# A change to a kernel

A Trainium2 kernel in raw Bass for eight cores. Each change is traced through the code before it is run; then its result is given, and at the end why.

## The inputs

From the reference program:

~~~python
kernel_name = 'mk_seq_postln_d1_jaxref_2048_8da6fa'
~~~

The reference program's inputs, by name, type and shape, before any split over the cores:

~~~text
L0_attn_x: float32 [8, 4096, 2048]
L0_attn_wq: float32 [2048, 2048]
L0_attn_wk: float32 [2048, 2048]
L0_attn_wv: float32 [2048, 2048]
L0_attn_wu: float32 [2048, 2048]
L0_attn_wo: float32 [2048, 2048]
L0_ffn_sim_matrix: float32 [2048, 16]
L0_ffn_gates: float32 [16]
L0_ffn_q_proj: float32 [16, 2048, 128]
L0_ffn_k_proj: float32 [16, 2048, 128]
L0_ffn_v_proj: float32 [16, 2048, 128]
L0_ffn_o_proj: float32 [16, 128, 2048]
~~~

## The kernel

This version passes the check below. Parts that the changes do not touch are left out, as marked.

~~~python
import contextlib
import math
import numpy as np
import ml_dtypes
import concourse.bass as bass
import concourse.mybir as mybir
from concourse.bass_utils import run_bass_kernel_spmd
F32 = mybir.dt.float32
BF16 = mybir.dt.bfloat16
AF = mybir.ActivationFunctionType
ALU = mybir.AluOpType
AX = mybir.AxisListType
L = 4096
D = 2048
NCH = 16
NH = 16
E = 16
NT = 32
ISC = 1.0 / math.sqrt(128.0)
# ... lines 20 to 22 left out
def build_program():
# ... lines 24 to 30 left out
    oproj_h = nc.dram_tensor("oprojh", [128, E, D], F32,
# ... lines 32 to 41 left out
    y32_s = nc.dram_tensor("y32_s", [D, L], F32, kind="Internal").ap()
    w3_s = nc.dram_tensor("w3_s", [80, L], BF16, kind="Internal").ap()
    identb_h = nc.inline_tensor(np.eye(128, dtype=ml_dtypes.bfloat16),
                                "c_identb").ap()
    identf_h = nc.inline_tensor(np.eye(128, dtype=np.float32),
                                "c_identf").ap()
    causal_np = np.where(np.arange(128)[:, None] >= np.arange(128)[None, :],
                         0.0, NEG).astype(ml_dtypes.bfloat16)
    causal_h = nc.inline_tensor(causal_np, "c_causal").ap()
    selg_np = np.zeros((128, E), dtype=np.float32)
    for h in range(128):
# ... lines 53 to 58 stand in the diff
        np.broadcast_to(np.array([1e-5], np.float32), (128, 1)).copy(),
        "c_cv").ap()
    sel3_np = np.zeros((80, E, 128), dtype=ml_dtypes.bfloat16)
    for h in range(E):
        for part in range(3):
            sel3_np[32 * part + h, h, :] = 1.0
    sel3_h = nc.inline_tensor(sel3_np.reshape(80, E * 128), "c_sel3").ap()
    A = contextlib.ExitStack()
    with A:
        sem = lambda n: A.enter_context(nc.semaphore(n))
        A.enter_context(nc.sbuf_tensor("fence", [128, 106000], BF16))
        top = [16512]
        def at(name, shape, dt=F32, off=None):
            size = 4 if dt == F32 else 2
            for n in shape[1:]:
                size *= n
            size = (size + 31) // 32 * 32
            if off is None:
                off = top[0]
            top[0] = off + size
            return nc.alloc_sbuf_tensor_at(name, shape, dt, offset=off)
# ... lines 80 to 82 left out
        ones128 = at("ones128", [128, 128], BF16)
        onesf = at("onesf", [128, 1])
# ... lines 85 to 92 stand in the diff
        negcs = at("negcs", [1, E])
        sigG = at("sigG", [1, E])
        sigbc = at("sigbc", [128, E])
        wrt = at("wrt", [128, NT, E])
        rt16_off = top[0]
        rt16 = at("rt16", [128, 5, 64])
        simsq = at("simsq", [128, NCH, E], off=rt16_off)
        top[0] = rt16_off + 1280
        rtc = at("rtc", [128, 12])
        rtk = at("rtk", [128, 4, 4])
        ar0_off = top[0]
        mid_off = ar0_off + 65536
        ar1_off = mid_off + 32768
        hi_off = ar1_off + 65536
# ... lines 107 to 111 left out
        arena0 = at("arena0", [128, NCH, D], BF16, off=ar0_off)
# ... lines 113 to 117 left out
        osb = at("osb", [128, 8, 512], off=hi_off)
# ... lines 119 to 123 left out
        assert top[0] <= top_off - 4096
        ou_0 = at("ou_0", [128, NCH, 512], BF16, off=mid_off)
        abuf = at("abuf", [128, 20, 512])
        xs = at("xs", [128, 4, 512])
# ... lines 128 to 135 stand in the diff
        rs1 = at("rs1", [128, 512])
        r128 = at("r128", [128, 512])
# ... lines 138 to 143 stand in the diff
        qfm = at("qfm", [128, L], BF16)
        kfm = at("kfm", [128, L], BF16)
        qacc = at("qacc", [128, 16, 128], off=mid_off)
        ybf_1 = at("ybf_1", [128, NCH, 256], BF16, off=hi_off)
        ybf_2 = at("ybf_2", [128, NCH, 256], BF16)
# ... lines 149 to 163 stand in the diff
        waoT_1 = at("waoT_1", [128, E, 512], BF16, off=hi_off)
# ... lines 165 to 170 left out
        sel3 = at("sel3", [80, E, 128], BF16)
        assert top[0] <= top_off
        with nc.psum_tensor("p0a", [1, 16], F32) as p0a, \
                nc.psum_tensor("p0b", [128, 16], F32) as p0b, \
                nc.psum_tensor("p0c", [128, 16], F32) as p0c:
            pass
        with nc.psum_tensor("pKV", [128, 1024], F32) as pKV, \
                nc.psum_tensor("pP", [128, 3, 1024], F32) as pP:
            pass
        with nc.psum_tensor("pN", [128, 2, 512], F32) as pN, \
                nc.psum_tensor("pQU", [128, 4, 512], F32) as pQU, \
# ... lines 182 to 187 stand in the diff
                nc.psum_tensor("pW", [128, 4, 512], F32) as pW, \
                nc.psum_tensor("pS1", [128, 512], F32) as pS1, \
                nc.psum_tensor("pS2", [128, 512], F32) as pS2:
            pass
        with nc.psum_tensor("pE0", [128, 1024], F32) as pE0, \
                nc.psum_tensor("pE1", [128, 1024], F32) as pE1, \
                nc.psum_tensor("pE2", [128, 1024], F32) as pE2, \
                nc.psum_tensor("pT3", [128, 512], BF16) as pT3:
            pass
        pPE = [pE1, pE2, pE0]
        with nc.psum_tensor("pAO", [128, 512], F32) as pAO, \
                nc.psum_tensor("pL", [128, 512], F32) as pL, \
                nc.psum_tensor("pO2", [128, 2, 512], F32) as pO2, \
                nc.psum_tensor("pSS", [128, 512], F32) as pSS, \
                nc.psum_tensor("pM", [128, 512], F32) as pM, \
                nc.psum_tensor("pS", [128, 2, 512], F32) as pS:
            pass
        def load_arena(e, arena, src, done):
            for g in range(4):
                e.dma_start(arena[:, 4 * g:4 * g + 4, :],
                            fmap(src)[:, 4 * g:4 * g + 4, :]
                            ).then_inc(done, 16)
        s_const = sem("consts_loaded")
        s_p0v = sem("setup_vector_step")
        s_p0s = sem("setup_scalar_step")
# ... lines 213 to 219 stand in the diff
                    (o1x128[:], o1x128_h[:]), (constv[:], cv_h[:]),
                    (identb[:], identb_h[:]), (identf[:], identf_h[:]),
                    (causal[:], causal_h[:])]:
# ... lines 223 to 231 stand in the diff
            e.tensor_scalar(sigG[:], sigG[:], 1.0, None,
# ... lines 233 to 243 left out
            e.tensor_tensor(
                simn[:, :, 0:16], simn[:, :, 0:16],
                simbc[:].rearrange("p (o b) -> p o b", o=1)
                .broadcast_to([128, NCH, E]), ALU.mult).then_inc(s_p0v, 1)
            e.wait_ge(s_p0p, 4)
            e.tensor_scalar(negcs[:], p0a[:], -1.0 / D, None,
                            ALU.mult).then_inc(s_p0v, 1)
# ... lines 251 to 253 left out
            e.tensor_tensor(
                simn[:, :, 0:16], simn[:, :, 0:16],
                simbc[:].rearrange("p (o b) -> p o b", o=1)
# ... lines 257 to 263 stand in the diff
            e.activation(simbc[0:1, :], p0a[:], AF.Sqrt).then_inc(s_p0s, 1)
        def pe_setup(e):
            e.wait_ge(s_p0v, 2)
            for j in range(NCH):
                mm = e.matmul(p0a[:], onesf[:], simsq[:, j, :],
                              start=(j == 0), stop=(j == NCH - 1))
            mm.then_inc(s_p0p, 1)
# ... lines 271 to 276 left out
            for j in range(NCH):
                mm = e.matmul(p0a[:], onesf[:], simn[:, j, 0:16],
                              start=(j == 0), stop=(j == NCH - 1))
            mm.then_inc(s_p0p, 1)
# ... lines 281 to 321 left out
        def po_kv(e):
            def load_x(q):
# ... lines 324 to 326 left out
                for g in range(4):
                    e.dma_start(xb[:, q % 2, 4 * g:4 * g + 4, :],
# ... lines 329 to 335 stand in the diff
                            ).then_inc(s_kx[g], 16)
# ... lines 337 to 383 left out
        def pe_kv(e):
# ... lines 385 to 391 left out
            def project(kind, G, j0, j1):
# ... lines 393 to 395 left out
                for j in range(j0, j1):
                    for nn in range(2):
                        mm = e.matmul(
# ... lines 399 to 402 left out
                if j1 == NCH:
                    mm.then_inc(s_kp if kind == "K" else s_vp, 1)
            def kv(G):
# ... lines 406 to 409 left out
                for h in range(8):
                    hs = slice(h * 128, (h + 1) * 128)
                    mm = e.matmul(pKV[:, hs], ktm[:, G % 3, hs],
# ... lines 413 to 415 left out
                                  skip_group_check=True)
                mm.then_inc(s_kvmm, 1)
# ... lines 418 to 440 left out
        def ac_kv(e):
            def cast_kv(p):
                e.wait_ge(s_kvmm, 32 * p + 32)
                e.activation(
                    KVb[:, 8 * p:8 * p + 8, :].rearrange("p a b -> p (a b)"),
                    pKV[:], AF.Copy).then_inc(s_kvb, 1)
            for G in range(64):
# ... lines 448 to 452 left out
                e.activation(ktm[:, G % 3, :], pP[:, use_of["K", G] % 3, :],
                             AF.Relu, scale=ISC).then_inc(s_kev, 1)
# ... lines 455 to 473 left out
        def pe_qu(e):
# ... lines 475 to 491 left out
            for hc in range(16):
# ... lines 493 to 499 left out
                for grp in range(16):
# ... lines 501 to 516 left out
                    mm.then_inc(s_q if grp < 8 else s_u, 1)
        def ac_qu(e):
            def relu(hc, s):
# ... lines 520 to 523 left out
                e.activation(qsb[:, s % 2, :],
                             pQU[:, (16 * hc + s) % 4, :], AF.Relu,
                             scale=ISC).then_inc(s_qev, 1)
            def square(hc, s):
                x = 8 * hc + s
                e.wait_ge(s_o, x + 1)
                if x >= 2:
                    e.wait_ge(s_n, x - 1)
                e.activation(osq[:, s % 2, :], pO[:, s % 2, :],
                             AF.Square).then_inc(s_osq, 1)
            def inverse(hc, s):
                x = 8 * hc + s
                e.wait_ge(s_iv, x + 1)
                e.activation(inv[:, s % 2, :], inv[:, s % 2, :],
                             AF.Ln).then_inc(s_inv, 1)
                e.wait_ge(s_inv, 2 * x + 1)
                e.activation(inv[:, s % 2, :], inv[:, s % 2, :], AF.Exp,
                             scale=-0.5).then_inc(s_inv, 1)
# ... lines 542 to 560 left out
        def ve_qu(e):
# ... lines 562 to 567 left out
            def scale(hc, s):
                x = 8 * hc + s
                e.wait_ge(s_inv, 2 * x + 2)
                e.tensor_tensor(osb[:, s, :], pO[:, s % 2, :],
                                inv[:, s % 2, :],
                                ALU.mult).then_inc(s_vb, 1)
# ... lines 574 to 603 left out
        s_oul = [sem(f"ou_loaded{i}") for i in range(2)]
# ... lines 605 to 612 stand in the diff
        s_rt = sem("rstd_step")
# ... lines 614 to 622 left out
        s_wts = sem("w_rows_stored")
# ... lines 624 to 727 left out
            store_w(7)
# ... lines 729 to 744 stand in the diff
                            simn[:, s - 3 + g, :],
                            abuf[:, (n - 3 + g) % 20, :],
# ... lines 747 to 756 stand in the diff
                             start=True, stop=True)
                for u in range(4):
                    us = slice(u * 128, (u + 1) * 128)
                    mm = e.matmul(pX[:, u, 16:17], vb1[0:1, us],
                                  onesf[0:1, :], start=True, stop=True)
                mm.then_inc(s_tt, 1)
            def wtrans(p):
                e.wait_ge(s_vu, NVU * p + 27)
                for u in range(4):
                    mm = e.transpose(pXw[:, u * 128:(u + 1) * 128],
                                     wrt[:, 4 * p + u, :], identf[:])
                mm.then_inc(s_wtp, 1)
            e.wait_ge(s_wo, 64)
            for c in range(8):
                e.wait_ge(s_oul[c % 2], 16 * (c // 2) + 16)
                for k in range(16):
# ... lines 773 to 775 left out
                    elif n == 0:
                        e.wait_ge(s_vb, 128)
                        e.wait_ge(s_uev, 128)
                    for j in range(NCH):
                        mm = e.matmul(
                            pW[:, n % 4, :],
# ... lines 782 to 787 stand in the diff
                    if c > 0 and k == 3:
                        ltrans(c - 1)
# ... lines 790 to 819 stand in the diff
                e.activation(rs1[:], rs1[:], AF.Exp,
                             scale=-0.5).then_inc(s_rt, 1)
            def tokens(p):
                e.wait_ge(s_vu, NVU * p + 2)
                e.activation(rtk[:, 2, :], rtk[:, 0, :], AF.Ln,
                             bias=constv[:, 0:1]).then_inc(s_tk, 1)
                e.activation(rtk[:, 3, :], rtk[:, 1, :], AF.Ln,
                             scale=float(D)).then_inc(s_tk, 1)
                e.wait_ge(s_tk, 4 * p + 2)
                e.activation(rtk[:, 2, :], rtk[:, 2, :], AF.Exp,
                             scale=-0.5).then_inc(s_tk, 1)
                e.activation(rtk[:, 3, :], rtk[:, 3, :], AF.Exp,
                             scale=0.5).then_inc(s_tk, 1)
# ... lines 833 to 835 left out
                             AF.Exp).then_inc(s_ex, 1)
# ... lines 837 to 847 stand in the diff
                        elif k == 6:
                            rexp(c - 1)
            for m in range(56, 64):
                p = m % 8
                e.wait_ge(s_ln, 2 * m + 2)
                e.dma_start(
                    fmap(y32_s)[:, 2 * p:2 * p + 2, 7 * 512:8 * 512],
                    abuf[:, (2 * m) % 20:(2 * m) % 20 + 2, :]
                ).then_inc(s_yst[m // 2 % 5], 16)
        def ve_wo(e):
            def add_res(n):
# ... lines 859 to 864 left out
                e.tensor_tensor(abuf[:, n % 20, :], pW[:, n % 4, :],
                                xs[:, n % 4, :], ALU.add).then_inc(s_av, 1)
            def variance(p):
                e.wait_ge(s_lg, 4 * p + 4)
# ... lines 869 to 879 stand in the diff
                if g == 0:
                    e.wait_ge(s_rt, 2 * p + 2)
                e.tensor_tensor(
                    ab, ab, mu1[:].rearrange("p (o n) -> p o n", o=1)
                    .broadcast_to([128, 2, 512]),
                    ALU.subtract).then_inc(s_ln, 1)
                e.wait_ge(s_ln, 2 * m + 1)
                e.tensor_tensor(
                    ab, ab, rs1[:].rearrange("p (o n) -> p o n", o=1)
                    .broadcast_to([128, 2, 512]),
                    ALU.mult).then_inc(s_ln, 1)
# ... lines 891 to 900 left out
            def route(p):
                n = NVU * p + 7
                e.wait_ge(s_tk, 4 * p + 4)
                e.tensor_tensor(rtk[:, 3, :], rtk[:, 3, :], rtk[:, 2, :],
                                ALU.mult).then_inc(s_vu, 1)
# ... lines 906 to 911 left out
                e.tensor_tensor(rtk[:, 3, :], rtk[:, 3, :], rtk[:, 2, :],
                                ALU.mult).then_inc(s_vu, 1)
# ... lines 914 to 943 left out
                e.tensor_tensor(d3(4), d3(1), d3(3),
                                ALU.subtract).then_inc(s_vu, 1)
                e.wait_ge(s_vu, n + 9)
                e.tensor_tensor(d3(2), d3(4), bcc(2),
                                ALU.mult).then_inc(s_vu, 1)
# ... lines 949 to 955 left out
                e.tensor_tensor(d3(3), d3(2), d3(1),
                                ALU.mult).then_inc(s_vu, 1)
                e.tensor_scalar(d3(4), d3(1), -1.0, 1e9, ALU.add,
                                ALU.mult).then_inc(s_vu, 1)
# ... lines 960 to 962 left out
            def route2(p):
                n = NVU * p + 7
                e.wait_ge(s_ex, p + 1)
                e.reduce_sum(col(0), d3(0), axis=AX.X).then_inc(s_vu, 1)
                e.wait_ge(s_vu, n + 17)
                e.reciprocal(rtc[:, 0:4], rtc[:, 0:4]).then_inc(s_vu, 1)
                e.tensor_tensor(d3(2), d3(0), d3(1),
                                ALU.mult).then_inc(s_vu, 1)
                e.wait_ge(s_vu, n + 19)
                e.tensor_tensor(wrt[:, 4 * p:4 * p + 4, :], d3(2), bcc(0),
                                ALU.mult).then_inc(s_vu, 1)
            def w_rows(p):
# ... lines 975 to 980 left out
                e.tensor_tensor(wres[:], pXw[:], w3r[0:16, :],
                                ALU.subtract).then_inc(s_wte, 1)
# ... lines 983 to 986 left out
                e.tensor_tensor(w3r[64:80, :], wres[:], wmid[:],
                                ALU.subtract).then_inc(s_wte, 1)
            e.memset(w3r[:], 0.0)
            for c in range(8):
                for k in range(16):
# ... lines 992 to 994 left out
                    if c > 0:
# ... lines 996 to 1005 left out
                        elif k == 10:
                            w_rows(c - 1)
            add_res(127)
            variance(7)
# ... lines 1010 to 1013 left out
            for g in range(8):
                norm(7, g)
                if g % 2 == 1:
# ... lines 1017 to 1024 stand in the diff
        trans_at = {first_of[1] + 4 + 7 * k: k for k in range(8)}
        trans_at.update({first_of[2] + 4 + 7 * k: 8 + k for k in range(8)})
        def wpart(pi, hf, j, nn):
# ... lines 1028 to 1030 left out
            return (arena0 if pi == 1 else arena1)[:, j, c0:c0 + 512]
        def po_mix(e):
# ... lines 1033 to 1043 stand in the diff
        def steps_of_tile(pi, g):
# ... lines 1045 to 1051 stand in the diff
                e.wait_ge(s_av, 128)
            elif x == 2:
                e.wait_ge(s_wte, WTE * 8)
            elif x == 16:
                e.wait_ge(s_pqb, 64)
            elif x == first_of[1]:
                e.wait_ge(s_pk, 64)
            elif x == first_of[2]:
                e.wait_ge(s_pv, 64)
            if x in trans_at:
                k = trans_at[x]
                src = qtm if k < 8 else ktm2
                e.wait_ge(s_mixs,
                          steps_of_tile(k // 8, 4 * (k % 8) + 3))
                if k > 0:
                    e.wait_ge(s_t3v, k)
                for u in range(4):
                    mm = e.transpose(pT3[:, u * 128:(u + 1) * 128],
                                     src[:, 4 * (k % 8) + u, :],
                                     identb[:])
                mm.then_inc(s_t3, 1)
            e.wait_ge(s_yb[i % 3], 16 * (i // 3 + 1))
# ... lines 1074 to 1079 stand in the diff
                        ybf[i % 3][:, j,
                                   (g % 2) * 128:(g % 2 + 1) * 128],
                        wpart(pi, hf, j, nn),
                        start=(j == 0), stop=(j == NCH - 1))
            mm.then_inc(s_pe, 1)
        def pe_mix(e):
            for x in range(2, len(items)):
                mix_item(e, x)
        def mix(e, x):
# ... lines 1089 to 1093 left out
            if x in trans_at:
                k = trans_at[x]
                dstf = qfm if k < 8 else kfm
                e.wait_ge(s_t3, k + 1)
# ... lines 1098 to 1102 left out
            e.tensor_tensor(
# ... lines 1104 to 1107 left out
                .broadcast_to([128, 8, 128]),
                ALU.mult).then_inc(s_mixs, 1)
            e.wait_ge(s_mixs, n + 1)
            e.reduce_sum(
# ... lines 1112 to 1114 left out
            if hf:
                e.wait_ge(s_mixs, n + 2)
                e.tensor_tensor(accf2[:], accf2[:], part,
                                ALU.add).then_inc(s_mixs, 1)
# ... lines 1119 to 1133 stand in the diff
        s_yl = [sem(f"y_block_loaded{i}") for i in range(4)]
# ... lines 1135 to 1138 left out
        s_hi = sem("shift_row_step")
        s_sT = sem("scores_t")
        s_exp = sem("probs_t")
        s_pva = sem("pv_accumulated")
# ... lines 1143 to 1155 stand in the diff
        SLOTS = 16
        def waoT(c):
            return waoT_1 if c % 2 else waoT_0
# ... lines 1159 to 1171 left out
        def sp_out(e):
# ... lines 1173 to 1181 left out
                ).then_inc(s_yl[n % 4], 16)
# ... lines 1183 to 1188 stand in the diff
            for n in range(3):
# ... lines 1190 to 1194 left out
        def po_out(e):
# ... lines 1196 to 1202 stand in the diff
                        a2[:, (2 * m) % 20:(2 * m) % 20 + 2, :]
# ... lines 1204 to 1206 left out
        def pe_out(e):
            def wait_bank(T, k):
# ... lines 1209 to 1212 left out
                elif prev < n1:
# ... lines 1214 to 1216 left out
            def max_block(T, b):
                u, kb = b // (T + 1), b % (T + 1)
                i = 4 * T + u
                N = 512 if kb < T else (u + 1) * 128
# ... lines 1221 to 1223 left out
                mm = e.matmul(pS[:, b % 2, 0:N],
# ... lines 1225 to 1227 left out
                if kb == T:
                    mm = e.matmul(pS[:, b % 2, N - 128:N], identb[:],
                                  causal[:], start=False, stop=True)
# ... lines 1231 to 1238 stand in the diff
                                  start=True, stop=True)
                mm.then_inc(s_mt, 1)
            def st_block(T, kb):
# ... lines 1242 to 1244 left out
                if kb == 0:
                    e.wait_ge(s_hi, 2 * T + 2)
# ... lines 1247 to 1250 left out
                mm = e.matmul(dst[:, q0:512], ones128[:], m2[:, q0:512],
                              start=False, stop=(kb < 4 * T))
                if kb >= 4 * T:
                    mm = e.matmul(dst[:, q0:q0 + 128], causal[:],
                                  identb[:], start=False, stop=True)
                mm.then_inc(s_sT, 1)
# ... lines 1257 to 1270 left out
            def w_bcast(T, ei):
                if ei < 2:
                    e.wait_ge(s_exp, c0(T + 1) + ei - 1)
                else:
                    e.wait_ge(s_wa, 16 * T + ei - 1)
                if T == 0 and ei == 0:
                    e.wait_ge(s_w3, 32)
                e.matmul(pS[:, ei % 2, :], sel3[:, ei, :],
                         w3[:, T * 512:(T + 1) * 512], start=True,
                         stop=True).then_inc(s_wb, 1)
            def p2_item(T, kb):
                if kb < 4 * T + 4:
# ... lines 1283 to 1305 stand in the diff
            for T in range(9):
                n1 = 4 * (T + 1)
                for k in range(SLOTS):
# ... lines 1309 to 1319 left out
                    if T > 0:
                        c = T - 1
                        n = 16 * c + k
# ... lines 1323 to 1329 stand in the diff
                                e.wait_ge(s_wa, 16 * c + ei + 1)
                            mm = e.matmul(
                                pO2[:, n % 2, :],
                                arena0[:, ei, k * 128:(k + 1) * 128],
                                waoT(c)[:, ei, :],
                                start=(ei == 0), stop=(ei == E - 1))
                            if ei == E - 1:
                                mm.then_inc(s_o2, 1)
                        if T < 8 and k == 5 and ei == 7:
                            shift_rows(T)
                        for b, pos in zip(b_items, at_b):
                            if pos == ei:
                                max_block(T, b)
                        for kb, pos in zip(k_items, at_k):
                            if pos == ei:
                                p2_item(T, kb)
                        for wi, pos in zip(w_items, at_w):
                            if pos == ei:
# ... lines 1348 to 1355 stand in the diff
                idx = c0(T) + b
                u, kb = b // (T + 1), b % (T + 1)
                N = 512 if kb < T else (u + 1) * 128
# ... lines 1359 to 1368 left out
            def shift_rows(T):
# ... lines 1370 to 1372 left out
                e.tensor_copy(m2[0:1, :], pM[0:1, :]).then_inc(s_hi, 1)
                e.wait_ge(s_hi, 2 * T + 1)
                e.tensor_tensor(m2[32:33, :], pM[0:1, :], m2[0:1, :],
                                ALU.subtract).then_inc(s_hi, 1)
            def ao_norm(T):
                e.wait_ge(s_il, 2 * T + 2)
                e.tensor_tensor(aoN[:], pAO[:], invL[:],
                                ALU.mult).then_inc(s_an, 1)
                e.wait_ge(s_an, T + 1)
            def scale(T, ei):
                x = 16 * T + ei
                e.wait_ge(s_wb, x + 1)
                e.tensor_tensor(waoT(T)[:, ei, :], aoN[:],
                                pS[:, ei % 2, :],
                                ALU.mult).then_inc(s_wa, 1)
            def add_res(n):
                e.wait_ge(s_o2, n + 1)
                e.wait_ge(s_yl[n % 4], 16 * (n // 4 + 1))
                if n >= 20:
                    m = n // 2
# ... lines 1393 to 1414 stand in the diff
                    ALU.mult).then_inc(s_vz, 1)
            e.memset(m2[:], 0.0).then_inc(s_m2z, 1)
            for T in range(10):
                n1 = 4 * (T + 1)
                for k in range(SLOTS):
# ... lines 1420 to 1427 stand in the diff
                        block_max(T, b)
# ... lines 1429 to 1432 left out
                    if T < 8:
                        if k == 4:
                            neg_max(T)
                        elif k == 5:
                            shift_rows(T)
                        elif k >= 11:
# ... lines 1439 to 1442 left out
        def ac_out(e):
            def probs(T, kb):
# ... lines 1445 to 1449 left out
                e.activation(pt[:, idx % 6, q0:512],
                             pS[:, (n1 + kb) % 2, q0:512], AF.Exp,
                             scale=ISC).then_inc(s_exp, 1)
            def inv_sum(T):
# ... lines 1454 to 1456 left out
                e.activation(invL[:], pL[:], AF.Ln).then_inc(s_il, 1)
# ... lines 1458 to 1472 stand in the diff
                    e.wait_ge(s_ss, n - 1)
# ... lines 1474 to 1481 stand in the diff
                             scale=-0.5).then_inc(s_rs, 1)
            for T in range(10):
                n1 = 4 * (T + 1)
                for k in range(SLOTS):
                    n = 16 * (T - 1) + k
                    if 1 <= n <= 128 and T > 0:
                        square(n - 1)
                    if T >= 2 and k == 1:
                        rsqrt(T - 2)
# ... lines 1491 to 1498 stand in the diff
        @block.tensor
# ... lines 1500 to 1515 left out
        def _(e):
            ac_setup(e)
# ... lines 1518 to 1523 stand in the diff
            po_kv(e)
# ... lines 1525 to 1565 left out
~~~

## The check

Each version is built for the chip and then run in the instruction-level simulator with its race detector on. The run must end, and the outputs must be finite and agree with the reference within bounds. A version can fail by a data race, a semaphore race, a deadlock, NaN or inf, wrong values, a read of memory that it has not written, or a refusal by the build. The simulator fills memory that was never written with NaN and refuses most reads of bytes that still belong to an earlier tile. The race detector takes semaphore waits and drains, with what follows from them, as order. Queue order serves between TensorE's matmuls and transposes, except in the row-tile case below; on another engine it does not order a compute instruction's write after an earlier compute instruction's read, whatever the distance. It also counts as data races, when nothing orders them, two engines on one PSUM bank and 32-partition quadrant, reads included; two matmuls from different row tiles of one tiling mode into one bank and quadrant; and two Pool instructions in which different Q7 cores both read or both write the same 16 partitions, the cores being counted from each operand's start partition. A wait on an engine's compute instruction covers its earlier compute instructions. Most reads of SBUF or PSUM bytes last written under another tensor's name are refused, padding included.

## Change 1, to the kernel above

~~~diff
--- before.py
+++ after.py
@@ -53,6 +53,9 @@
         if h % 32 < E:
             selg_np[h, h % 32] = 1.0
     selg_h = nc.inline_tensor(selg_np, "c_selg").ap()
+    bm_np = np.zeros((128, 128), dtype=np.float32)
+    bm_np[16::32, :] = 1.0 / D
+    bm_h = nc.inline_tensor(bm_np, "c_bm").ap()
     o1x128_h = nc.inline_tensor(np.ones((1, 128), dtype=np.float32),
                                 "c_o1x128").ap()
     cv_h = nc.inline_tensor(
@@ -85,8 +88,9 @@
         o1x128 = at("o1x128", [1, 128])
         constv = at("constv", [128, 1])
         nc.const_aps.register(F32, 1e-5, constv[:, 0:1])
-        osum = at("osum", [128, E], BF16)
-        osumf = at("osumf", [128, E])
+        bm = at("bm", [128, 128])
+        osum = at("osum", [128, E])
+        omean = at("omean", [128, E])
         simn = at("simn", [128, NCH, 32])
         selg = at("selg", [128, E])
         simbc = at("simbc", [128, E])
@@ -128,8 +132,8 @@
         assert top[0] <= ar1_off + 32768
         ou_1 = at("ou_1", [128, NCH, 512], BF16, off=hi_off)
         ou = [ou_0, ou_1]
-        asq1 = at("asq1", [128, 2, 512], BF16)
-        acp = at("acp", [128, 2, 512], BF16)
+        s2c = at("s2c", [128, 512])
+        top[0] += 2048
         mu1 = at("mu1", [128, 512])
         musq1 = at("musq1", [128, 512])
         vb1 = at("vb1", [128, 512])
@@ -138,6 +142,7 @@
         w3r = at("w3r", [80, 512], BF16)
         wmid = at("wmid", [E, 512], BF16)
         wres = at("wres", [E, 512])
+        asq1 = at("asq1", [128, 5, 512], BF16)
         assert top[0] <= top_off
         vtm = at("vtm", [128, NT, 128], BF16, off=mid_off)
         ybf_0 = at("ybf_0", [128, NCH, 256], BF16)
@@ -149,15 +154,17 @@
         ybf = [ybf_0, ybf_1, ybf_2]
         qtm = at("qtm", [128, NT, 128], BF16)
         ktm2 = at("ktm2", [128, NT, 128], BF16)
+        ostg = [at("ostg_0", [128, D], off=ar0_off + 49152),
+                at("ostg_1", [128, D], off=ar0_off + 57344),
+                at("ostg_2", [128, D], off=hi_off + 16384)]
+        top[0] = hi_off + 32768
         wstage = at("wstage", [128, 8, 128], BF16)
         accf1 = at("accf1", [128, 128])
         accf2 = at("accf2", [128, 128])
         assert top[0] <= top_off
-        mu = at("mu", [128, 512], off=mid_off + 8192)
-        rstd = at("rstd", [128, 512])
+        rstd = at("rstd", [128, 512], off=mid_off + 8192)
         aoN = at("aoN", [128, 512])
         invL = at("invL", [128, 512])
-        musq = wrt[:].rearrange("p a b -> p (a b)")
         a2 = at("a2", [128, 20, 512], off=ar1_off)
         waoT_0 = at("waoT_0", [128, E, 512], BF16)
         w3 = at("w3", [80, L], BF16)
@@ -182,6 +189,8 @@
                 nc.psum_tensor("pO", [128, 2, 512], F32) as pO:
             pass
         with nc.psum_tensor("pX", [128, 4, 32], F32) as pX:
+            pass
+        with nc.psum_tensor("pBS", [128, 512], F32) as pBS:
             pass
         with nc.psum_tensor("pXw", [16, 512], F32) as pXw, \
                 nc.psum_tensor("pR", [128, 512], F32) as pR, \
@@ -213,7 +222,7 @@
         s_p0p = sem("setup_tensor_step")
         def sp_setup(e):
             for dst, src in [
-                    (selg[:], selg_h[:]),
+                    (selg[:], selg_h[:]), (bm[:], bm_h[:]),
                     (simn[:, :, 0:16],
                      sim_h.rearrange("(a p) b -> p a b", p=128)),
                     (sigG[:], gates_h.rearrange("e o -> o e")),
@@ -223,9 +232,10 @@
                 e.dma_start(dst, src).then_inc(s_const, 16)
         def ve_setup(e):
             e.memset(ones128[:], 1.0)
-            e.memset(simn[:, :, 16:32], 0.0)
+            e.memset(simn[:, :, 16:17], 1.0)
+            e.memset(simn[:, :, 17:32], 0.0)
             e.memset(onesf[:], 1.0).then_inc(s_p0v, 1)
-            e.wait_ge(s_const, 128)
+            e.wait_ge(s_const, 144)
             e.tensor_tensor(simsq[:], simn[:, :, 0:16], simn[:, :, 0:16],
                             ALU.mult).then_inc(s_p0v, 1)
             e.wait_ge(s_p0s, 1)
@@ -257,7 +267,7 @@
                 .broadcast_to([128, NCH, E]), ALU.add).then_inc(s_p0v, 1)
             e.tensor_copy(sigbc[:], p0c[:]).then_inc(s_p0v, 1)
         def ac_setup(e):
-            e.wait_ge(s_const, 128)
+            e.wait_ge(s_const, 144)
             e.activation(sigG[:], sigG[:], AF.Exp,
                          scale=-1.0).then_inc(s_p0s, 1)
             e.wait_ge(s_p0p, 1)
@@ -329,7 +339,7 @@
                                 fmap(x_fm)[:, 4 * g:4 * g + 4,
                                            q * 512:(q + 1) * 512]
                                 ).then_inc(s_xa[q % 2], 16)
-            e.wait_ge(s_const, 128)
+            e.wait_ge(s_const, 144)
             for g in range(4):
                 e.dma_start(xb[:, 0, 4 * g:4 * g + 4, :],
                             fmap(x_fm)[:, 4 * g:4 * g + 4, 0:512]
@@ -605,8 +615,12 @@
         s_xp = [sem(f"xres_loaded{i}") for i in range(4)]
         s_wg = sem("wo_block")
         s_av = sem("a_added")
-        s_sq = sem("a_squared_copied")
-        s_st = sem("stats_summed")
+        s_sq = sem("a_squared")
+        s_st = sem("squares_of_four_blocks")
+        s_rc = sem("logits_and_sums_copied")
+        s_s2 = sem("square_sums_copied")
+        s_bm = sem("mean_on_all_rows")
+        s_bs = sem("mean_square_on_all_rows")
         s_lg = sem("logits_of_four_blocks")
         s_mm1 = sem("mean_step")
         s_var = sem("variance_step")
@@ -729,16 +743,18 @@
         def pe_wo(e):
             def stats(n):
                 s = n % 16
-                e.wait_ge(s_sq, 2 * n + 2)
-                if s == 0 and n > 0:
-                    e.wait_ge(s_mm1, 2 * (n // 16))
-                    e.wait_ge(s_var, 2 * (n // 16))
-                e.matmul(pS1[:], ones128[:], acp[:, n % 2, :],
-                         start=(s == 0), stop=(s == 15))
-                e.matmul(pS2[:], ones128[:], asq1[:, n % 2, :],
-                         start=(s == 0), stop=(s == 15)
-                         ).then_inc(s_st, 1)
                 if s % 4 == 3:
+                    e.wait_ge(s_sq, n + 1)
+                    if s == 3 and n > 3:
+                        e.wait_ge(s_rc, n // 16)
+                        e.wait_ge(s_s2, n // 16)
+                    for g in range(4):
+                        mm = e.matmul(
+                            pS2[32 * g:32 * g + 32, :], ones128[:, 0:32],
+                            asq1[:, (n - 3 + g) % 5, :],
+                            start=(s == 3), stop=(s == 15),
+                            skip_group_check=True)
+                    mm.then_inc(s_st, 1)
                     for g in range(4):
                         mm = e.matmul(
                             pR[32 * g:32 * g + 32, :],
@@ -747,10 +763,19 @@
                             start=(s == 3), stop=(s == 15),
                             skip_group_check=True)
                     mm.then_inc(s_lg, 1)
-            def ltrans(p):
-                e.wait_ge(s_var, 2 * p + 2)
+            def means(p):
+                e.wait_ge(s_rc, p + 1)
+                if p > 0:
+                    e.wait_ge(s_mm1, 2 * p)
+                e.matmul(pS1[:], bm[:], r128[:], start=True,
+                         stop=True).then_inc(s_bm, 1)
+                e.wait_ge(s_s2, p + 1)
                 if p > 0:
                     e.wait_ge(s_wte, WTE * p)
+                e.matmul(pBS[:], bm[:], s2c[:], start=True,
+                         stop=True).then_inc(s_bs, 1)
+            def ltrans(p):
+                e.wait_ge(s_var, p + 1)
                 for u in range(4):
                     us = slice(u * 128, (u + 1) * 128)
                     e.matmul(pX[:, u, 0:16], r128[:, us], selg[:],
@@ -782,6 +807,8 @@
                             arena0[:, j, k * 128:(k + 1) * 128],
                             ou[c % 2][:, j, :],
                             start=(j == 0), stop=(j == NCH - 1))
+                        if c > 0 and k == 1 and j == 12:
+                            means(c - 1)
                     mm.then_inc(s_wg, 1)
                     if n > 0:
                         stats(n - 1)
@@ -790,30 +817,32 @@
                     if c > 0 and k == 9:
                         wtrans(c - 1)
             stats(127)
-            mix_item(e, 0)
+            mix_item(e, 0, lambda: means(7))
             ltrans(7)
             mix_item(e, 1)
             wtrans(7)
         def ac_wo(e):
-            def square_copy(n):
+            def square(n):
                 e.wait_ge(s_av, n + 1)
-                if n >= 2:
-                    e.wait_ge(s_st, n - 1)
-                e.activation(asq1[:, n % 2, :], abuf[:, n % 20, :],
+                if n >= 5:
+                    e.wait_ge(s_st, (n - 5) // 4 + 1)
+                e.activation(asq1[:, n % 5, :], abuf[:, n % 20, :],
                              AF.Square).then_inc(s_sq, 1)
-                e.activation(acp[:, n % 2, :], abuf[:, n % 20, :],
-                             AF.Copy).then_inc(s_sq, 1)
+            def square_sums(p):
+                e.wait_ge(s_st, 4 * p + 4)
+                if p > 0:
+                    e.wait_ge(s_bs, p)
+                e.activation(s2c[:], pS2[:], AF.Copy).then_inc(s_s2, 1)
             def mean(p):
-                e.wait_ge(s_st, 16 * p + 16)
+                e.wait_ge(s_bm, p + 1)
                 if p > 0:
                     e.wait_ge(s_ln, 16 * p)
-                    e.wait_ge(s_var, 2 * p)
-                e.activation(mu1[:], pS1[:], AF.Copy,
-                             scale=1.0 / D).then_inc(s_mm1, 1)
-                e.activation(musq1[:], pS1[:], AF.Square,
-                             scale=1.0 / D).then_inc(s_mm1, 1)
+                    e.wait_ge(s_var, p)
+                e.activation(mu1[:], pS1[:], AF.Copy).then_inc(s_mm1, 1)
+                e.activation(musq1[:], pS1[:],
+                             AF.Square).then_inc(s_mm1, 1)
             def rsqrt(p):
-                e.wait_ge(s_var, 2 * p + 2)
+                e.wait_ge(s_var, p + 1)
                 e.activation(rs1[:], vb1[:], AF.Ln,
                              bias=constv[:, 0:1]).then_inc(s_rt, 1)
                 e.wait_ge(s_rt, 2 * p + 1)
@@ -837,11 +866,14 @@
             for c in range(9):
                 for k in range(16):
                     n = 16 * c + k
+                    if c > 0 and k == 1:
+                        square_sums(c - 1)
                     if 1 <= n <= 128:
-                        square_copy(n - 1)
+                        square(n - 1)
                     if c > 0:
                         if k == 1:
                             mean(c - 1)
+                        elif k == 2:
                             rsqrt(c - 1)
                         elif k == 4:
                             tokens(c - 1)
@@ -869,11 +901,11 @@
                 if p > 0:
                     e.wait_ge(s_tt, p)
                     e.wait_ge(s_rt, 2 * p)
-                e.tensor_copy(r128[:], pR[:]).then_inc(s_var, 1)
+                e.tensor_copy(r128[:], pR[:]).then_inc(s_rc, 1)
                 e.wait_ge(s_mm1, 2 * p + 2)
-                e.scalar_tensor_tensor(vb1[:], pS2[:], 1.0 / D, musq1[:],
-                                       ALU.mult,
-                                       ALU.subtract).then_inc(s_var, 1)
+                e.wait_ge(s_bs, p + 1)
+                e.tensor_tensor(vb1[:], pBS[:], musq1[:],
+                                ALU.subtract).then_inc(s_var, 1)
             def norm(p, g):
                 m = 8 * p + g
                 ab = abuf[:, (2 * m) % 20:(2 * m) % 20 + 2, :]
@@ -1017,8 +1049,15 @@
                     mix(e, g // 2)
         s_pk = sem("pk_loaded")
         s_pv = sem("pv_loaded")
-        s_op = sem("oproj_loaded")
-        s_os = sem("osum_step")
+        s_op = [sem(f"oproj_loaded{i}") for i in range(3)]
+        s_os = sem("omean_step")
+        s_oc = sem("oproj_centered")
+        stage_of = [h % 3 for h in range(12)] + [2] * 4
+        stage_user = [max([g for g in range(h) if stage_of[g] == stage_of[h]]
+                          + [-1]) for h in range(E)]
+        stage_count = [16 * (1 + sum(stage_of[g] == stage_of[h]
+                                     for g in range(h)))
+                       for h in range(E)]
         s_mixs = sem("mix_step")
         s_t3 = sem("qk_transposed")
         s_t3v = sem("qk_evicted")
@@ -1033,11 +1072,14 @@
             load_arena(e, arena0, pallh["pallk"], s_pk)
             e.wait_ge(s_pe, first_of[1])
             load_arena(e, arena1, pallh["pallv"], s_pv)
+        def ac_mix(e):
             e.wait_ge(s_pe, first_of[2])
-            for g4 in range(4):
-                e.dma_start(arena0[:, 4 * g4:4 * g4 + 4, :],
-                            oproj_h[:, 4 * g4:4 * g4 + 4, :]
-                            ).then_inc(s_op, 16)
+            e.wait_ge(s_t3, 8)
+            for h in range(E):
+                if h >= 3:
+                    e.wait_ge(s_oc, stage_user[h] + 1)
+                e.dma_start(ostg[stage_of[h]][:], oproj_h[:, h, :]
+                            ).then_inc(s_op[stage_of[h]], 16)
         def sp_mix(e):
             for i in range(3, len(seq)):
                 load_y(e, i)
@@ -1045,7 +1087,7 @@
             x = max(x for x, it in enumerate(items)
                     if it[1] == pi and it[2] == g)
             return steps_before[x + 1]
-        def mix_item(e, x):
+        def mix_item(e, x, between=None):
             i, pi, g, hf = items[x]
             if x == 0:
                 e.wait_ge(s_pq, 64)
@@ -1074,6 +1116,8 @@
             if x >= 3:
                 e.wait_ge(s_mixs, steps_before[x - 3] + 1)
             for j in range(NCH):
+                if j == 4 and between:
+                    between()
                 for nn in range(2):
                     mm = e.matmul(
                         pPE[x % 3][:, nn * 512:(nn + 1) * 512],
@@ -1119,15 +1163,24 @@
                 e.wait_ge(s_mixs, n + 3)
                 e.tensor_copy(dst[:, g, :], accf2[:]).then_inc(s_mixs, 1)
             if pi == 2 and hf and g >= 16:
-                if g == 16:
-                    e.wait_ge(s_op, 64)
-                e.reduce_sum(osumf[:, g - 16:g - 15], arena0[:, g - 16, :],
+                h = g - 16
+                src = ostg[stage_of[h]]
+                e.wait_ge(s_op[stage_of[h]], stage_count[h])
+                e.reduce_sum(osum[:, h:h + 1], src[:],
                              axis=AX.X).then_inc(s_os, 1)
+                e.wait_ge(s_os, 2 * h + 1)
+                e.tensor_scalar(omean[:, h:h + 1], osum[:, h:h + 1],
+                                1.0 / D, None,
+                                ALU.mult).then_inc(s_os, 1)
+                e.wait_ge(s_os, 2 * h + 2)
+                if h == 12:
+                    e.wait_ge(s_oc, 12)
+                e.tensor_scalar(arena0[:, h, :], src[:],
+                                omean[:, h:h + 1], None,
+                                ALU.subtract).then_inc(s_oc, 1)
         def ve_mix(e):
             for x in range(4, len(items)):
                 mix(e, x)
-            e.wait_ge(s_os, 16)
-            e.tensor_copy(osum[:], osumf[:]).then_inc(s_os, 1)
         s_m2z = sem("shift_rows_zeroed")
         s_w3 = sem("w_rows_loaded")
         s_wb = sem("w_broadcast")
@@ -1143,13 +1196,10 @@
         s_il = sem("inverse_sum_step")
         s_an = sem("ao_normalized")
         s_wa = sem("wao_pair_scaled")
-        s_mu = sem("out_mean_summed")
-        s_muv = sem("out_mean_evicted")
         s_o2 = sem("out_block")
         s_vq = sem("out_block_added")
         s_sq2 = sem("out_block_squared")
         s_ss = sem("out_sumsq")
-        s_vr = sem("out_variance")
         s_rs = sem("out_rstd_step")
         s_vz = sem("ln2_step")
         s_zst = [sem(f"z_stored{i}") for i in range(10)]
@@ -1183,6 +1233,7 @@
             e.wait_ge(s_wts, 128)
             e.wait_ge(s_pe, len(items))
             e.wait_ge(s_mixs, steps_before[-1])
+            e.wait_ge(s_oc, 16)
             e.dma_start(w3[:], w3_s).then_inc(s_w3, 16)
             e.dma_start(sel3[:].rearrange("p a b -> p (a b)"),
                         sel3_h[:]).then_inc(s_w3, 16)
@@ -1196,7 +1247,7 @@
             for c in range(8):
                 for p in range(8):
                     m = 8 * c + p
-                    e.wait_ge(s_vz, 2 * m + 2)
+                    e.wait_ge(s_vz, m + 1)
                     e.dma_start(
                         fmap(z_fm)[:, 2 * p:2 * p + 2,
                                    c * 512:(c + 1) * 512],
@@ -1231,8 +1282,6 @@
                 mm.then_inc(s_s1, 1)
             def shift_rows(T):
                 e.wait_ge(s_nm, T + 1)
-                if T > 1:
-                    e.wait_ge(s_muv, 2 * (T - 1))
                 for u in range(4):
                     mm = e.matmul(pM[0:1, u * 128:(u + 1) * 128],
                                   negm[:, u:u + 1], identf[:],
@@ -1283,23 +1332,10 @@
                     st_block(T, kb)
                 if kb >= 2:
                     pv_block(T, kb - 2)
-            def out_mean(c):
-                if c == 0:
-                    e.wait_ge(s_os, 17)
-                if c < 7:
-                    e.wait_ge(s_hi, 2 * c + 4)
-                elif c > 0:
-                    e.wait_ge(s_muv, 2 * c)
-                for ei in range(E):
-                    mm = e.matmul(
-                        pM[:], osum[:, ei:ei + 1].broadcast_to([128, 128]),
-                        waoT(c)[:, ei, :], start=(ei == 0),
-                        stop=(ei == E - 1))
-                mm.then_inc(s_mu, 1)
             def sumsq(n):
                 e.wait_ge(s_sq2, n + 1)
                 if n % 16 == 0 and n > 0:
-                    e.wait_ge(s_vr, n // 16)
+                    e.wait_ge(s_rs, 2 * (n // 16) - 1)
                 e.matmul(pSS[:], ones128[:], asq[:, n % 2, :],
                          start=(n % 16 == 0),
                          stop=(n % 16 == 15)).then_inc(s_ss, 1)
@@ -1323,7 +1359,7 @@
                         if n >= 2:
                             e.wait_ge(s_vq, n - 1)
                     if T == 1 and k == 0:
-                        e.wait_ge(s_op, 64)
+                        e.wait_ge(s_oc, 16)
                     for ei in range(E):
                         if T > 0:
                             if k == 0:
@@ -1348,8 +1384,6 @@
                                 w_bcast(T, wi)
                     if T > 0 and n > 0:
                         sumsq(n - 1)
-                    if T > 0 and k == 12:
-                        out_mean(c)
             sumsq(127)
         def ve_out(e):
             def block_max(T, b):
@@ -1393,22 +1427,11 @@
                     e.wait_ge(s_zst[m % 10], 16 * (m // 10))
                 e.tensor_tensor(a2[:, n % 20, :], pO2[:, n % 2, :],
                                 ys[:, n % 4, :], ALU.add).then_inc(s_vq, 1)
-            def variance(c):
-                e.wait_ge(s_ss, 16 * c + 16)
-                e.wait_ge(s_muv, 2 * c + 2)
-                e.scalar_tensor_tensor(rstd[:], pSS[:], 1.0 / D, musq,
-                                       ALU.mult,
-                                       ALU.subtract).then_inc(s_vr, 1)
             def norm(c, p):
                 m = 8 * c + p
                 ab = a2[:, (2 * m) % 20:(2 * m) % 20 + 2, :]
                 if p == 0:
                     e.wait_ge(s_rs, 2 * c + 2)
-                e.tensor_tensor(
-                    ab, ab, mu[:].rearrange("p (o n) -> p o n", o=1)
-                    .broadcast_to([128, 2, 512]),
-                    ALU.subtract).then_inc(s_vz, 1)
-                e.wait_ge(s_vz, 2 * m + 1)
                 e.tensor_tensor(
                     ab, ab, rstd[:].rearrange("p (o n) -> p o n", o=1)
                     .broadcast_to([128, 2, 512]),
@@ -1420,8 +1443,6 @@
                     n = 16 * (T - 1) + k
                     if 1 <= n <= 128 and T > 0:
                         add_res(n - 1)
-                    if T >= 2 and k == 1:
-                        variance(T - 2)
                     b_items = [b for b in range(n1)
                                if T < 8 and p1_slot(T, b) == k]
                     for b in b_items[:len(b_items) // 2]:
@@ -1458,15 +1479,6 @@
                 e.wait_ge(s_il, 2 * T + 1)
                 e.activation(invL[:], invL[:], AF.Exp,
                              scale=-1.0).then_inc(s_il, 1)
-            def mean(c):
-                e.wait_ge(s_mu, c + 1)
-                if c > 0:
-                    e.wait_ge(s_vz, 16 * c)
-                    e.wait_ge(s_vr, c)
-                e.activation(mu[:], pM[:], AF.Copy,
-                             scale=1.0 / D).then_inc(s_muv, 1)
-                e.activation(musq, pM[:], AF.Square,
-                             scale=1.0 / D).then_inc(s_muv, 1)
             def square(n):
                 e.wait_ge(s_vq, n + 1)
                 if n >= 2:
@@ -1474,8 +1486,10 @@
                 e.activation(asq[:, n % 2, :], a2[:, n % 20, :],
                              AF.Square).then_inc(s_sq2, 1)
             def rsqrt(c):
-                e.wait_ge(s_vr, c + 1)
-                e.activation(rstd[:], rstd[:], AF.Ln,
+                e.wait_ge(s_ss, 16 * c + 16)
+                if c > 0:
+                    e.wait_ge(s_vz, 8 * c)
+                e.activation(rstd[:], pSS[:], AF.Ln, scale=1.0 / D,
                              bias=constv[:, 0:1]).then_inc(s_rs, 1)
                 e.wait_ge(s_rs, 2 * c + 1)
                 e.activation(rstd[:], rstd[:], AF.Exp,
@@ -1491,8 +1505,6 @@
                     for kb in range(n1):
                         if T < 8 and p2_slot(T, kb) == k:
                             probs(T, kb)
-                    if 1 <= T <= 8 and k == 12:
-                        mean(T - 1)
                     if T < 8 and k == 11:
                         inv_sum(T)
         block = A.enter_context(nc.Block())
@@ -1518,6 +1530,7 @@
             ac_kv(e)
             ac_qu(e)
             ac_wo(e)
+            ac_mix(e)
             ac_out(e)
         @block.gpsimd
         def _(e):
~~~

### Trace

1. Hunks in order.
 - Constant `bm_h` [128,128] F32: rows 16, 48, 80, 112 hold 1/D.
 - SBUF: `bm`, F32 `osum`, `omean`; `asq1`/`acp` become `s2c` plus a 2048-byte skip; `asq1` [128,5,512] goes after `wres`; `ostg_0..2` are added; `mu` and `musq` go.
 - PSUM: `pBS` gets its own `with` block, before the `pXw`, `pR`... group.
 - Setup: `simn` column 16 is 1.0; the s_const wait is 144.
 - Wo phase: quadrant-packed square sums, `means`, `square_sums`, and new semaphores s_rc, s_s2, s_bm, s_bs.
 - Mix: oproj is staged by ACT DMAs and centred into `arena0`.
 - Out: mean path removed; `rsqrt` reads pSS; s_vz counts one per pair.

2. Setup count. The diff adds one `(bm[:], bm_h[:])` DMA, so 8 × 16 = 128 becomes 9 × 16 = 144; all three visible waits (ve, ac, po) move together. `e.memset(simn[:, :, 16:17], 1.0)` and the memset of 17:32 precede the s_p0v increment on VectorE, and the setup matmuls read only `simn[:, j, 0:16]`. Later VectorE increments cover both memsets for PE.

3. Logits with the sum column. pR[32g:32g+32] accumulates `simn[:, s-3+g, :]` (32 columns) against F32 `abuf`. Row 32g+16 therefore becomes the sum over features of its blocks. `bm_np[16::32, :]` picks rows 16, 48, 80, 112 with 1/D, so `bm.T @ r128` gives the mean on every row. `selg` has zeros at rows h%32 ≥ 16, so the new sum rows do not enter the routing, provided they are finite.

4. Square sums. pS2[32g:32g+32] gets `ones128[:, 0:32].T @ asq1`: 32 equal rows. Row 32g+16 is among them, and bm sums the four quadrants with 1/D. Four column tiles write different quadrants of one bank with the same K=128 rows; start at s == 3 clears each quadrant separately. Operands are bf16 by bf16, and outputs start at 0, 32, 64, 96 as pR's already do. Is column tiling a row-tile conflict? All use rows 0 to 127, so no.

5. asq1 ring of five. stats at n=3 waits s_sq ≥ 4 and reads slots 0..3. square(5) rewrites slot 0, waiting s_st ≥ (0)//4+1 = 1, met by group n=3. square(7) rewrites slot 2: waits 1; block 2 is in the first group. square(8) rewrites slot 3: (3)//4+1 = 1. square(9) rewrites slot 4, block 4: (4)//4+1 = 2, group ending at 7, which needs squares 0..7. The last, square(127), needs (122)//4+1 = 31, group ending 123. No cycle.

6. pS2 and pR reuse. At n=19, `e.wait_ge(s_rc, 1)` and `e.wait_ge(s_s2, 1)`. s_s2 comes from square_sums(0), run by ACT at c=1, k=1, before square(16), after s_st ≥ 4. s_rc comes from VectorE `variance(0)` after s_lg ≥ 4. Both are released by stats(15), issued at c=1, k=0. PE reaches stats(19) at n=20, so this is satisfiable.

7. means(p) ordering. It is issued inside k == 1, j == 12, n=17 of c=1; the W group accumulates in another bank, pW. It waits s_rc ≥ 1, which needs VectorE to reach variance(0). Where VectorE calls variance in the c, k loop is left out, but the old chain already made stats(16) wait on variance's steps in the same slot, after the W group. VectorE needs only add_res of blocks whose W groups are issued: add_res(16) needs s_wg ≥ 17 (k=0). If variance were placed after add_res(17), it would wait for the group n=17, which PE cannot end before means. The tail offers a hint: `add_res(127)` then `variance(7)`, so in the loop add_res(n-1) with n=17 gives add_res(16), then variance(0) at k=1 by the same pattern. Of the W groups add_res(16) waits only for group 16, complete before n=17. On ACT, square_sums(0) comes before square(16) at k=1, after square(15). That progresses.

8. Inside variance: copy r128 → s_rc, then waits s_mm1 ≥ 2p+2 and s_bs ≥ p+1. ACT's mean(0) at k=1 waits s_bm ≥ 1, after square(16), which needs add_res(16), done earlier on VectorE under step 7's order. Had variance come before add_res(16), ACT's square(16) would wait on VectorE stuck at s_mm1, closing a cycle; the old square_copy order imposed the same constraint with mean after square_copy at k=1. Means second half waits s_s2 ≥ 1, met by square_sums. For p > 0, s_mm1 ≥ 2p guards pS1's reader, mean(p-1).

9. means' pBS wait: `e.wait_ge(s_wte, WTE * p)` at c = p+1, k=1. s_wte comes from w_rows(p-1), done by VectorE at c=p, k=10, after wtrans(p-1) at c=p, k=9: earlier on PE. It suggests pBS shares a bank with pXw: separate `with` blocks allocate from the same base, so pX, pBS and pXw start at one place. Readers then: pX's by VectorE's tokens and route before wtrans, pXw's by w_rows. ltrans(p) writes pX after pBS is written; pBS's reader is the vb1 subtract, s_var ≥ p+1, and ltrans waits exactly that. The removed s_wte wait in ltrans is carried by means on the same queue.

10. Are pX and pXw uses of stale names trouble? pX[:, u, 0:17] is written fully before reading, pXw by transposes. In pE's mix phase, bank 0 belongs to pE0. pPE order is pE1, pE2, pE0: items 0 and 1 use banks 2..5, and item 2 waits `s_wte ≥ WTE * 8`. At means(7) inside mix_item 0 (j == 4), pBS is bank 0, outside pE1's banks 2 and 3. Wo phase banks: pXw 0, pR 1, pW 2..5, pS1 6, pS2 7. pS1 sits at 6 with pT3, transposed much later. mix_item(0) waits `s_av ≥ 128` or similar, so pW is drained.

11. Deadlock at the tail: means(7) waits s_rc ≥ 8 and s_s2 ≥ 8, from VectorE after add_res(127) and ACT at c=8, k=1. Does mix_item(0) depend on VectorE past variance? x=0 waits s_pq and s_av ≥ 128; both precede variance(7). No cycle shown.

12. Reuse of r128, s2c, vb1, rs1. r128 copy p waits s_tt ≥ p and s_rt ≥ 2p; means(p-1)'s PE read precedes ltrans(p-1) on PE, whose s_tt follows. s2c rewrite waits s_bs ≥ p. vb1 rewrite: read by PE (s_tt) and ACT Ln (s_rt). musq1 rewrite waits s_var ≥ p; mu1 waits s_ln ≥ 16p. mean at c=p+1 k=1 waiting s_ln ≥ 16p needs norm(p-1, 0..7) completed by VectorE before then; the old mean sat at the same ACT slot, with the same wait, so the norm placement is unchanged. PE's means(p) second half does not wait on s_ln, except s_mm1 ≥ 2p, earlier.

13. VectorE operands: `e.tensor_tensor(vb1[:], pBS[:], musq1[:])` has one PSUM input, legal. rs1 Ln reads vb1 with bias.

14. SBUF wo layout. Old 2×2048 bytes for asq1 + acp become s2c 2048 + 2048 skipped, so mu1 onward is unmoved. New asq1 is 5120 bytes after wres. abuf starts at mid_off+16384 (ou_0 is 16 KiB), 40960 long, then xs 8192 reaches mid_off+65536 = ar1_off+32768. ou_1 at hi_off takes 16384, then 4096, then mu1, musq1, vb1, rs1, r128 10240, w3r 1024, wmid 1024, wres 2048, asq1 5120: at least 39936 from hi_off.

15. Total to the limit. fence is 212000 bytes; top_off's line is left out. Start 16512. The small tiles are partly hidden, so the exact total cannot be formed; the mix-phase hi-side users show 32768 + wstage 2048 + accf 1024 = 35840 below top_off, less than 39936. From the printed large parts: ar0..hi_off is 163840. If top_off is about 16512+212000 = 228512, hi_off must be ≤ 188576 and ar0_off ≤ 24736, leaving 8224 for small tiles. Known ones: wrt 2048, rt16 1280, simn 2048, ones128 256, identb 256, causal 256, identf 512, o1x128 512, bm 512, selg, simbc, sigbc, osum, omean, negcs, sigG 64 each = 448, constv, onesf, rtc, rtk 32+32+64+64 = 192. Sum 8320: recounted next.

16. Recount: 256+256+256 = 768; identf+o1x128+bm = 1536 → 2304; simn 16×32×4 = 2048 → 4352; wrt 32×16×4 = 2048 → 6400; rt16 1280 → 7680; seven 64s → 8128; onesf 32, constv 32, rtc 64, rtk 64 → 8320. That exceeds 8224 by 96 only under a guessed top_off; the fence tensor's own base may be higher, and top_off may be 16512+212000 or the 224 KiB end, 229376 (limit 9088). The deciding line is left out, and the 2048-byte skip plus simn reuse read like a fitted layout. `osb` at hi_off (16384) with `top_off - 4096` is no tighter.

17. Staging. ostg_0/1 lie in arena0's last 16 KiB: rows j=12..15. ostg_2 is at hi_off+16384, 8192 bytes. What lies there? ybf_1 at hi_off 8192, ybf_2 to hi_off+16384, then qtm 8192 (16384..24576), ktm2 (24576..32768). So ostg_2 covers qtm, and `top[0] = hi_off + 32768` restores wstage. qtm's readers are PE transposes k=0..7; ACT waits `s_t3 ≥ 8`. Its writers finish before.

18. arena0 as ostg_0/1: pi==1 weights (pallk) are read in arena0 until first_of[2]; `s_pe ≥ first_of[2]` guards. ostg_0 for h=0,3,6,9, ostg_1 for h=1,4,7,10, ostg_2 for 2,5,8,11,12..15. Writing arena0[:, 12..15] needs ostg_0 (rows 12,13) and ostg_1 (14,15) free: h=9, 10 last readers; `if h == 12: wait_ge(s_oc, 12)`. arena0 rows 0..11 are written while pallk is done: s_op waits imply the DMA followed s_pe. Bytes last written under ostg names at rows 12..15 are rewritten in full before PE reads. stage_user[12]=11, [13]=12; DMA h=12 waits s_oc ≥ 12, fine. stage_count[12] = 16×5 = 80 with h=2,5,8,11 before: correct.

19. Does ACT's stall deadlock? ac_mix on ACT waits s_pe ≥ first_of[2], and s_t3 ≥ 8 from PE transposes k=0..7, at first_of[1]+4+7k, the last at +53; PE gets that far without ACT's help, as eviction for pi 0 and 1 is VectorE. Centring needs g ≥ 16 of pi 2. ACT runs h=0..2 then waits s_oc; VectorE supplies it. The Pool DMA for pallk/pallv stays. Casting: F32 DMA on ACT (HWDGE), F32 to F32; same dtype, legal. tensor_scalar with F32 [P,1] scalar, writes bf16.

20. Semantics: subtracting the mean over D per input row makes every token's output zero-mean over D given the residual y also zero-mean (LN1 output without gain). mean(attn+y)=0, so variance = E[x²]; Ln(pSS/D + eps). y32 normalised has mean zero across D by mu1. oproj layout: rows (p, h) with D along free, waoT contracts p. Correct.

21. Out phase waits. sumsq at n%16==0: `s_rs ≥ 2*(n//16)-1`: the Ln of chunk n//16-1 read pSS. ACT's rsqrt(c) runs at T=c+2, k=1, after square(16(c+1)), before PE's sumsq(16(c+1)) is needed for square beyond +1; square(n+2) waits s_ss ≥ n+1, later than rsqrt. rstd rewrite waits s_vz ≥ 8c: norm(c-1) all eight. These norms run on VectorE during T=c+1, before rsqrt(c). add_res's m reuse waits on z stores, and z store waits s_vz ≥ m+1. Fine. pSS read and PE writes are ordered by the wait s_ss ≥ 16c+16.

22. Removed s_muv waits: pM now has writers shift_rows only, readers VectorE copy and subtract under s_hi. shift_rows(T+1) waits s_nm ≥ T+2, VectorE neg_max(T+1), later than shift_rows(T) on VectorE; a wait on an engine's compute instruction covers its earlier compute instructions, so pM order holds. rstd at mid_off+8192 moves down 2048; other vtm-area tiles (aoN, invL) shift with it. vtm spans mid_off..+8192, and rstd is beyond; ybf_0 there is finished by PE items, with aoN first written in out phase. aoN's start depends on s_il, whose chain runs through PE's out matmuls after mix reads of ybf_0 by queue order. rstd's end, mid_off+14336, lies below qfm at mid_off+16384.

23. omean/osum: s_os after reduce 2h+1, after scale 2h+2, waited each; h starts at 0 in order. sp_out's `s_oc ≥ 16` guards w3, sel3 loads, which may overlay wstage or ostg_2; waoT_1 at hi_off (16384) precedes ostg_2. PE waits s_oc ≥ 16 at T == 1, k == 0.

24. Weighing. No data or wait fault follows from the printed lines. The riskiest new access is the oproj DMA into qtm's bytes and arena0's tail, closed by `e.wait_ge(s_t3, 8)`, `s_pe ≥ first_of[2]` and `wait_ge(s_oc, 12)`. Residual doubts are the hidden top_off and VectorE's slot for variance. The forecast is a pass.

Verdict before the run: it passes the check (chance of passing: 72 in 100).

### Result

The version passed the check. It also gave the right result on a Trainium2 chip.

## Why change 1 passed

A near version failed with a data race:

~~~text
RaceCondition: Single-core race (core 0)
WRITE(wstage_106) without proper synchronization with prior op READ(w3r_91) that updates w_rows_stored to 128, but this WRITE only waited on w_rows_stored >= 112. The prior op is SDMA packets on HWDGE queue of SP (qSPDynamicHW) engines 0,1,2,3,4,5,6,7,8,9,10,11,12,13,14,15 (#307 on engine 0).
Prior Instruction I-33081 :  SP DMACopy out=[dt.bfloat16@w3_s_set+3584:[[4096, 80], [1, 512]]] in=[dt.bfloat16@w3r_91_set:[[512, 80], [1, 512]]] queue=qSPDynamicHW mode=Copy oob_is_err=True cce_op=AluOpType.bypass single_packet=False ant_dge_precooked=True  update:S[w_rows_stored]+=16
[cut]
~~~

From that version to this one:

~~~diff
--- before.py
+++ after.py
@@ -133,6 +133,6 @@
         ou_1 = at("ou_1", [128, NCH, 512], BF16, off=hi_off)
         ou = [ou_0, ou_1]
-        asq1 = at("asq1", [128, 5, 512], BF16)
         s2c = at("s2c", [128, 512])
+        top[0] += 2048
         mu1 = at("mu1", [128, 512])
         musq1 = at("musq1", [128, 512])
@@ -143,4 +143,5 @@
         wmid = at("wmid", [E, 512], BF16)
         wres = at("wres", [E, 512])
+        asq1 = at("asq1", [128, 5, 512], BF16)
         assert top[0] <= top_off
         vtm = at("vtm", [128, NT, 128], BF16, off=mid_off)
@@ -190,5 +191,5 @@
         with nc.psum_tensor("pX", [128, 4, 32], F32) as pX:
             pass
-        with nc.psum_tensor("pB", [128, 512], F32) as pB:
+        with nc.psum_tensor("pBS", [128, 512], F32) as pBS:
             pass
         with nc.psum_tensor("pXw", [16, 512], F32) as pXw, \
@@ -772,5 +773,5 @@
                 if p > 0:
                     e.wait_ge(s_wte, WTE * p)
-                e.matmul(pB[:], bm[:], s2c[:], start=True,
+                e.matmul(pBS[:], bm[:], s2c[:], start=True,
                          stop=True).then_inc(s_bs, 1)
             def ltrans(p):
@@ -904,5 +905,5 @@
                 e.wait_ge(s_mm1, 2 * p + 2)
                 e.wait_ge(s_bs, p + 1)
-                e.tensor_tensor(vb1[:], pB[:], musq1[:],
+                e.tensor_tensor(vb1[:], pBS[:], musq1[:],
                                 ALU.subtract).then_inc(s_var, 1)
             def norm(p, g):
~~~

The tightest place is the SBUF overlay above `hi_off`. `wstage` starts at hi_off + 32768 and is 2048 bytes long. `store_w(7)` is a DMA that reads `w3r` late, and it is done only when `w_rows_stored` reaches 128.

In this version `ou_1` (16384), `s2c` (2048), the skip `top[0] += 2048` and five tiles of 2048 bytes put `w3r` at 30720..31744, below `wstage`. The kernel before the change had it at the same offset, through `asq1` and `acp` of 2048 bytes each. `wstage` now lies exactly on `wres`, which compute engines use and no printed DMA reads.

The near version put the 5120-byte `asq1` before `s2c` and had no skip. That moved `w3r` up 3072 bytes to 33792..34816, the last 1024 bytes of `wstage`. The message names that pair: the `wstage_106` write waited for 112 while the DMA that reads `w3r` and writes at `w3_s_set+3584` (7 × 512, so `store_w(7)`) brings the count to 128.

The rule is in the message: a write over bytes that a DMA still reads must be ordered after that DMA, and a wait that covers only the count of earlier DMAs (here 112 of 128) does not give that. Moving `asq1` after `wres` removes the overlap of `w3r` with `wstage` instead; the skip only keeps `mu1` to `wres` at their old offsets, where `w3r` lies under `ktm2` (24576..32768), as it did before the change. `asq1` then covers `accf1` and `accf2` at 34816..35840. Its last reader, `stats(127)`, precedes `mix_item` 0 on the PE queue; the waits in `mix` are partly left out.

The trace in hindsight. The forecast was right. One detail is false: step 22 gives mid_off+14336 as the end of `rstd`, but `rstd` ends at mid_off+10240 and 14336 is the end of `invL`; all three tiles still lie below `qfm`, so its conclusion stands. Step 14 came nearest the deciding fact with "mu1 onward is unmoved" and the end at 39936, both of which recount correctly. It never set `w3r` at 30720..31744 against `wstage` at 32768..34816, so the overlay that sank the near version was not tested, nor `asq1` over `accf1` and `accf2`. Step 24 named the oproj staging as riskiest.

Step 7 inferred where `variance` runs, and steps 15 and 16 a value of `top_off`, both from left-out lines; step 9 inferred the bank of `pBS` from the printed `with` blocks. The result settles that the layout fits and that no deadlock follows.

To carry over. When a scratch tile in a bump-allocated overlay grows or moves, recompute the offset of every tile after it and compare each with the next phase's tiles on those bytes. Give most care to tiles that an asynchronous DMA still reads, since the later writer's wait may cover only earlier DMAs.
